# A change to a kernel

A Trainium2 kernel in raw Bass. Each change is traced through the code before it is run; then its result is given, and at the end why.

## The inputs

From the reference program:

~~~python
kernel_name = 'mk_gnn_preln_d1_gnn_r32_d316df'
_drawn_inputs = setup_inputs
def setup_inputs(seed: int=0):
    np.random.seed(seed)
    _w = jnp.asarray
    def _rec_inputs():
        import jax
        import jax.numpy as jnp
        _gk = jax.random.key(seed)
        x = -0.0009044 + 1 * jax.random.normal(jax.random.fold_in(_gk, 1), (3125, 16), jnp.float32)
        src = jax.random.randint(jax.random.fold_in(_gk, 2), (100000,), 0, 3125, jnp.int32)
        dst = jnp.minimum((3125 * jax.random.uniform(jax.random.fold_in(_gk, 3), (100000,)) ** 2.0).astype(jnp.int32), 99999)
        _o = jnp.argsort(dst, stable=True)
        src = src[_o]
        dst = dst[_o]
        edge_attr_8 = 0.000398945 + 1.00003 * jax.random.normal(jax.random.fold_in(_gk, 11), (100000, 8), jnp.float32)
        return (x, src, dst, edge_attr_8)
    x, src, dst, edge_attr_8 = _rec_inputs()
    def _L0_gnn_setup():
        import jax, jax.numpy as jnp
        import numpy as np
        N_NODES = 3125
        N_EDGES = 25000
        IN_C = 16
        OUT_C = 16
        EDGE_DIM = 8
        HIDDEN = 64
        def _layernorm(h, w, b, eps=1e-05):
            mu = jnp.mean(h, axis=-1, keepdims=True)
            var = jnp.mean(jnp.square(h - mu), axis=-1, keepdims=True)
            return (h - mu) * jax.lax.rsqrt(var + eps) * w + b
        key = jax.random.key(seed)
        ks = jax.random.split(key, 12)
        x = jax.random.normal(ks[0], (N_NODES, IN_C), dtype=jnp.float32)
        edge_index = jax.random.randint(ks[1], (2, N_EDGES), 0, N_NODES, dtype=jnp.int64)
        edge_attr = jax.random.normal(ks[2], (N_EDGES, EDGE_DIM), dtype=jnp.float32)
        s1 = 1.0 / np.sqrt(EDGE_DIM)
        s2 = 1.0 / np.sqrt(HIDDEN)
        s3 = 1.0 / np.sqrt(IN_C)
        W1 = jax.random.uniform(ks[3], (EDGE_DIM, HIDDEN), jnp.float32, -s1, s1)
        b1 = jax.random.uniform(ks[4], (HIDDEN,), jnp.float32, -s1, s1)
        W2 = jax.random.uniform(ks[5], (HIDDEN, OUT_C * IN_C), jnp.float32, -s2, s2)
        b2 = jax.random.uniform(ks[6], (OUT_C * IN_C,), jnp.float32, -s2, s2)
        root = jax.random.uniform(ks[7], (IN_C, OUT_C), jnp.float32, -s3, s3)
        bias = jnp.zeros((OUT_C,), jnp.float32)
        ln_w = jnp.ones((OUT_C,), jnp.float32)
        ln_b = jnp.zeros((OUT_C,), jnp.float32)
        return {'x': x, 'edge_index': edge_index, 'edge_attr': edge_attr, 'W1': W1, 'b1': b1, 'W2': W2, 'b2': b2, 'root': root, 'bias': bias, 'ln_w': ln_w, 'ln_b': ln_b}
    _L0_gnn_all = _L0_gnn_setup()
    _L0_gnn_in = {k: v for k, v in _L0_gnn_all.items() if k in ('W1', 'b1', 'W2', 'b2', 'root', 'bias', 'ln_w', 'ln_b')}
    del _L0_gnn_all
    return {'x': x, 'src': src, 'dst': dst, 'edge_attr_8': edge_attr_8, 'L0_gnn_W1': _L0_gnn_in['W1'], 'L0_gnn_b1': _L0_gnn_in['b1'], 'L0_gnn_W2': _L0_gnn_in['W2'], 'L0_gnn_b2': _L0_gnn_in['b2'], 'L0_gnn_root': _L0_gnn_in['root'], 'L0_gnn_bias': _L0_gnn_in['bias'], 'L0_gnn_ln_w': _L0_gnn_in['ln_w'], 'L0_gnn_ln_b': _L0_gnn_in['ln_b']}
def setup_inputs(seed=0):
    import zlib
    import numpy as np
    out = dict(_drawn_inputs(seed))
    spreads = {'L0_gnn_bias': (0.0, 0.1), 'L0_gnn_ln_w': (1.0, 0.2), 'L0_gnn_ln_b': (0.0, 0.1)}
    factors = {}
    for name, (base, spread) in spreads.items():
        noise = np.random.default_rng([zlib.crc32(name.encode()), seed]).standard_normal(out[name].shape)
        drawn = base * np.exp(spread * noise) if base else spread * noise
        out[name] = jnp.asarray(drawn.astype(out[name].dtype))
    for name, factor in factors.items():
        out[name] = (out[name] * factor).astype(out[name].dtype)
    return out
~~~

## The kernel

This version passes the check below.

~~~python
import concourse.bass as bass
from concourse import mybir
from contextlib import ExitStack
P = 128
N_NODES = 3125
N_EDGES = 100000
C = 16
ED = 8
HID = 64
HALVES = P // HID
TILES = 4
GE = TILES * P
HE = GE // HALVES
NG = -(-N_EDGES // GE)
WINS = -(-N_NODES // P)
SUMS = WINS * P
PAD_DST = SUMS
PE_TILE = TILES - 1
PAIR = 2
BUFS = 6
PAIRS = BUFS // PAIR
AHEAD = 4
SPAN = 32
MC = 2 * C + 1
BANK = 512
LOW = 256
CHUNKS = LOW // P
HIGHS = -(-N_NODES // LOW)
SCALE = 2.0 ** 13
FLOOR = -8.0
EPS = 1e-5
def gnn_layer(nc, x, edge_t, edge_src, edge_dst, pick_src, dst_rows, w1, b1, w2, b2, root, rows,
              x_table, span_table, out):
    fp32, i32, fp16, u8 = mybir.dt.float32, mybir.dt.int32, mybir.dt.float16, mybir.dt.uint8
    ALU, ACT, AX = mybir.AluOpType, mybir.ActivationFunctionType, mybir.AxisListType
    ROWS2 = NG // 2
    FULL = N_NODES // P
    REST = N_NODES - FULL * P
    KC = P // C
    CH = -(-WINS // KC)
    EROWS = 1 + HALVES * ED
    AC = C + 1
    with ExitStack() as ctx:
        def sb(name, shape, dt=fp32):
            return ctx.enter_context(nc.sbuf_tensor(name, shape, dt))
        def ps(name, shape):
            return ctx.enter_context(nc.psum_tensor(name, shape, fp32))
        def sem(name):
            return ctx.enter_context(nc.semaphore(name))
        x_in = sb("x_in", [P, WINS, C])
        xh = sb("xh", [P, WINS, C])
        xh_b = sb("xh_b", [P, WINS, C])
        sq = sb("sq", [P, WINS, C])
        cen = sb("cen", [P, WINS, C])
        root_part = sb("root_part", [P, WINS, C])
        stat = sb("stat", [P, 3, WINS])
        one = sb("one", [P, 1])
        eps = sb("eps", [P, 1])
        warm = sb("warm", [P, 1])
        row_params = sb("row_params", [P, 3, C])
        ident = sb("ident", [P, P])
        root_diag = sb("root_diag", [P, P])
        close = sb("close", [MC, AC])
        xT = sb("xT", [P, CH, P])
        node_i = sb("node_i", [P, SUMS], i32)
        dst_sb = sb("dst_sb", [ROWS2, 2, GE], i32)
        span_f = sb("span_f", [ROWS2, 2, 2], i32)
        span_w = sb("span_w", [ROWS2, 2, 2], i32)
        spans = sb("spans", [1, NG * 2], i32)
        w1_diag = sb("w1_diag", [P, P])
        w2_diag = sb("w2_diag", [P, HALVES * C * C])
        xh_scaled = sb("xh_scaled", [P, WINS, C])
        pick_hi = sb("pick_hi", [P, CHUNKS, C, HIGHS], fp16)
        pick_lo = sb("pick_lo", [P, CHUNKS, C, HIGHS], fp16)
        lower_f = sb("lower_f", [HIGHS, C, HIGHS])
        lower = sb("lower", [HIGHS, C, HIGHS], fp16)
        minus_i = sb("minus_i", [P, CHUNKS], i32)
        minus = sb("minus", [P, CHUNKS])
        tiny = sb("tiny", [P, 1])
        ea = [sb(f"ea{i}", [P, HE]) for i in range(BUFS)]
        src_ix = [sb(f"src_ix{i}", [P, TILES], i32) for i in range(BUFS)]
        dst_ix = [sb(f"dst_ix{i}", [P, TILES], i32) for i in range(BUFS)]
        mx = [sb(f"mx{i}", [P, TILES, MC]) for i in range(BUFS)]
        pick_ix = [sb(f"pick_ix{i}", [P, PAIR * P], i32) for i in range(PAIRS)]
        low_away = sb("low_away", [P, CHUNKS, PAIR * P], fp16)
        high_away = sb("high_away", [HIGHS, PAIR * P], fp16)
        low_hot = [sb(f"low_hot{i}", [P, CHUNKS, PAIR * P], fp16) for i in range(PAIRS)]
        high_hot = [sb(f"high_hot{i}", [HIGHS, PAIR * P], fp16) for i in range(PAIRS)]
        hT = [sb(f"hT{i}", [P, HE]) for i in range(2)]
        prod = [sb(f"prod{i}", [P, TILES, C, C]) for i in range(2)]
        onehot = [sb(f"onehot{i}", [P, TILES, SPAN]) for i in range(BUFS)]
        onehot_x = sb("onehot_x", [P, TILES, SPAN])
        acc = sb("acc", [MC, SUMS])
        sums = [ps(f"sums{i}", [P, BANK]) for i in range(2)]
        hps = ps("hps", [P, BANK])
        picked = ps("picked", [P, BANK])
        we = [ps(f"we{i}", [P, TILES, C * C]) for i in range(2)]
        pT = we[0][:, 0:2, :].rearrange("p t c -> p (t c)")
        closed = we[1][:, 0:2, :].rearrange("p t c -> p (t c)")[:, 0:WINS * AC]
        s_x = sem("s_x")
        s_par = sem("s_par")
        s_w = sem("s_w")
        s_dst = sem("s_dst")
        s_one = sem("s_one")
        s_fill = sem("s_fill")
        s_ones = sem("s_ones")
        s_warm = sem("s_warm")
        s_eaz = sem("s_eaz")
        s_eaf = sem("s_eaf")
        s_iota = sem("s_iota")
        s_id0 = sem("s_id0")
        s_id = sem("s_id")
        s_low = sem("s_low")
        s_byte = sem("s_byte")
        s_minus = sem("s_minus")
        s_dz = sem("s_dz")
        s_diag = sem("s_diag")
        s_close0 = sem("s_close0")
        s_close = sem("s_close")
        s_v = sem("s_v")
        s_var = sem("s_var")
        s_sd = sem("s_sd")
        s_xh = sem("s_xh")
        s_table = sem("s_table")
        s_tables = sem("s_tables")
        s_xT = sem("s_xT")
        s_xTc = sem("s_xTc")
        s_root = sem("s_root")
        s_rootc = sem("s_rootc")
        s_spanw = sem("s_spanw")
        s_spand = sem("s_spand")
        s_span = sem("s_span")
        s_ea = [sem(f"s_ea{i}") for i in range(BUFS)]
        s_src = [sem(f"s_src{i}") for i in range(BUFS)]
        s_dst_ix = [sem(f"s_dst_ix{i}") for i in range(BUFS)]
        s_gath = [sem(f"s_gath{i}") for i in range(BUFS)]
        s_pix = [sem(f"s_pix{i}") for i in range(PAIRS)]
        s_away = sem("s_away")
        s_hots = sem("s_hots")
        s_pick = sem("s_pick")
        s_sel = sem("s_sel")
        s_hps = sem("s_hps")
        s_h = sem("s_h")
        s_we = sem("s_we")
        s_prod = sem("s_prod")
        s_msg = sem("s_msg")
        s_oh = sem("s_oh")
        s_sum = sem("s_sum")
        s_ohx = sem("s_ohx")
        s_sumx = sem("s_sumx")
        s_acc = sem("s_acc")
        s_all = sem("s_all")
        s_closed = sem("s_closed")
        s_pre = sem("s_pre")
        s_act = sem("s_act")
        s_fin = sem("s_fin")
        s_out = sem("s_out")
        block = ctx.enter_context(nc.Block())
        ROUNDS = NG // BUFS
        def ahead(n, b, early, k, m):
            new = early + m if early is not None and early + m < BUFS else None
            return n + m, (b + m) % BUFS, new, k + (b + m) // BUFS
        def loop_groups(eng, step):
            for n in range(BUFS):
                step(n, n, n, 1)
            with eng.Fori(1, ROUNDS) as it:
                for b in range(BUFS):
                    step(it * BUFS + b, b, None, it + 1)
            for n in range(ROUNDS * BUFS, NG):
                step(n, n % BUFS, None, n // BUFS + 1)
        def groups_left(n):
            return NG - 1 - n if isinstance(n, int) else NG
        def first_node(eng, n):
            return eng.value_load(spans[0:1, bass.ds(2 * n, 1)], min_val=0, max_val=N_NODES - 1)
        def further_spans(eng, n):
            return eng.value_load(spans[0:1, bass.ds(2 * n + 1, 1)], min_val=0, max_val=N_NODES // SPAN)
        @block.sync
        def _(sp):
            sp.dma_start(x_in[:, :, :], x.rearrange("(w p) c -> p w c", p=P)).then_inc(s_x, 16)
            def load(n, b, early, k):
                if early is None:
                    sp.wait_ge(s_hps, n - BUFS + 1)
                sp.dma_start(ea[b][1:EROWS, :], edge_t[bass.ds(n, 1), :, :].rearrange("a f e -> (a f) e")).then_inc(s_ea[b], 16)
                if early is None:
                    sp.wait_ge(s_gath[b], 16 * PE_TILE * (k - 1))
                sp.dma_start(src_ix[b][:, :], edge_src[bass.ds(n, 1), :, :].rearrange("a p t -> (a p) t")).then_inc(s_src[b], 16)
                if early is None:
                    sp.wait_ge(s_msg, n - BUFS + 2)
                sp.dma_start(dst_ix[b][:, :], edge_dst[bass.ds(n, 1), :, :].rearrange("a p t -> (a p) t")).then_inc(s_dst_ix[b], 16)
                if b % PAIR == 0:
                    q = b // PAIR
                    if early is None:
                        sp.wait_ge(s_hots, (k - 2) * PAIRS + (q + 1))
                    sp.dma_start(pick_ix[q][:, :], pick_src[bass.ds((k - 1) * PAIRS + q, 1), :]
                                 .to_broadcast([P, PAIR * P])).then_inc(s_pix[q], 16)
            sp.wait_ge(s_eaz, BUFS)
            load(0, 0, 0, 1)
            load(1, 1, 1, 1)
            sp.wait_ge(s_xh, 1)
            sp.dma_start(x_table.rearrange("(w p) c -> p w c", p=P), xh[:, :, :]).then_inc(s_table, 16)
            load(2, 2, 2, 1)
            sp.wait_ge(s_spanw, 1)
            sp.dma_start(span_table.rearrange("(r k) -> r k", k=4), span_w[:, :, :].rearrange("r a b -> r (a b)")).then_inc(s_spand, 16)
            sp.wait_ge(s_spand, 16)
            sp.dma_start(spans[:, :], span_table.rearrange("(a k) -> a k", a=1)).then_inc(s_span, 16)
            for n in range(3, BUFS):
                load(n, n, n, 1)
            with sp.Fori(1, ROUNDS) as it:
                for b in range(BUFS):
                    load(it * BUFS + b, b, None, it + 1)
            for n in range(ROUNDS * BUFS, NG):
                load(n, n % BUFS, None, n // BUFS + 1)
            sp.wait_ge(s_table, 16)
            sp.wait_ge(s_fin, 1)
            sp.dma_start(out[0:FULL * P, :].rearrange("(w p) c -> p w c", p=P), cen[:, 0:FULL, :]).then_inc(s_out, 16)
            sp.dma_start(out[FULL * P:N_NODES, :], cen[0:REST, FULL, :]).then_inc(s_out, 16)
            sp.wait_ge(s_out, 32)
        @block.gpsimd
        def _(pool):
            for b in range(BUFS):
                nc.gpsimd.memset(ea[b][:, :], 0.0).then_inc(s_eaz, 1)
            nc.gpsimd.memset(root_diag[:, :], 0.0).then_inc(s_dz, 1)
            nc.gpsimd.memset(ident[:, :], 0.0).then_inc(s_id0, 1)
            nc.gpsimd.memset(lower_f[:, :, :], FLOOR).then_inc(s_id0, 1)
            nc.gpsimd.iota(minus_i[:, :], pattern=[[-P, CHUNKS]], base=0, channel_multiplier=-1).then_inc(s_byte, 1)
            pool.wait_ge(s_eaz, BUFS)
            for b in range(BUFS):
                nc.gpsimd.memset(ea[b][0:1, :], 1.0).then_inc(s_eaf, 1)
            pool.wait_ge(s_id0, 2)
            nc.gpsimd.affine_select(out=ident[:, :], in_=ident[:, :], compare_op=ALU.not_equal, fill=1.0,
                                    base=0, pattern=[[-1, P]], channel_multiplier=1).then_inc(s_id, 1)
            nc.gpsimd.affine_select(out=lower_f[:, :, :], in_=lower_f[:, :, :], compare_op=ALU.not_equal, fill=0.0,
                                    base=0, pattern=[[0, C], [-1, HIGHS]], channel_multiplier=1).then_inc(s_low, 1)
            nc.gpsimd.iota(node_i[:, :], pattern=[[1, SUMS]], base=0, channel_multiplier=0).then_inc(s_iota, 1)
            added = pool.alloc_register("groups_added")
            pool.reg_mov(added, 3)
            pool.wait_ge(s_table, 16)
            def gather(n, b, early, k):
                if early is None and not isinstance(n, int):
                    so_far = pool.snap(added, min_val=1, max_val=NG)
                    filled = pool.snap(16 * k)
                    pool.wait_ge(s_src[b], filled)
                    pool.wait_ge(s_pick, so_far)
                    pool.reg_add(added, added, 1)
                else:
                    pool.wait_ge(s_src[b], 16 * k)
                    if early is None:
                        pool.wait_ge(s_pick, n - BUFS + 3)
                for t in range(PE_TILE):
                    pool.indirect_dma_start(
                        out=mx[b][:, t, C + 1:MC], out_offset=None, in_=x_table,
                        in_offset=bass.IndirectOffsetOnAxis(ap=src_ix[b][:, t:t + 1], axis=0)).then_inc(s_gath[b], 16)
            loop_groups(pool, gather)
        @block.scalar
        def _(act):
            act.dma_start(dst_sb[:, :, :], dst_rows.rearrange("(r h) e -> r h e", h=2)).then_inc(s_dst, 16)
            act.wait_ge(s_one, 3)
            nc.scalar.activation(warm[:, 0:1], one[:, :], ACT.Sqrt).then_inc(s_warm, 1)
            act.wait_ge(s_var, 1)
            nc.scalar.activation(stat[:, 1, :], stat[:, 0, :], ACT.Sqrt, scale=1.0 / C, bias=eps[:, :]).then_inc(s_sd, 1)
            act.wait_ge(s_fill, 2)
            for h in range(HALVES):
                act.dma_start(w1_diag[1 + h * ED:1 + (h + 1) * ED, h * HID:(h + 1) * HID], w1).then_inc(s_w, 16)
                act.dma_start(w1_diag[0:1, h * HID:(h + 1) * HID], b1).then_inc(s_w, 16)
                act.dma_start(w2_diag[h * HID:(h + 1) * HID, h * C * C:(h + 1) * C * C], w2).then_inc(s_w, 16)
            act.wait_ge(s_dz, 1)
            for k in range(KC):
                act.dma_start(root_diag[k * C:(k + 1) * C, k * C:(k + 1) * C], root).then_inc(s_diag, 16)
            act.dma_start(row_params[:, :, :], rows).then_inc(s_par, 16)
            act.wait_ge(s_close0, 1)
            act.dma_start(close[AC:MC, 0:C], b2).then_inc(s_close, 16)
            act.wait_ge(s_minus, 1)
            def pick_hots(n, b, early, k):
                q = b // PAIR
                act.wait_ge(s_pix[q], 16 * k)
                if early is None or early >= PAIR:
                    act.wait_ge(s_hots, (k - 1) * PAIRS + q)
                byte = pick_ix[q][:, :].bitcast(u8).rearrange("p (e k) -> p k e", k=4)
                for c in range(CHUNKS):
                    nc.scalar.activation(low_away[:, c, :], byte[:, 0, :], ACT.Abs, bias=minus[:, c:c + 1])
                nc.scalar.activation(high_away[:, :], byte[0:HIGHS, 1, :], ACT.Abs, bias=minus[0:HIGHS, 0:1]).then_inc(s_away, 1)
                if early is None:
                    act.wait_ge(s_pick, n - BUFS + PAIR)
                act.wait_ge(s_away, (k - 1) * PAIRS + (q + 1))
                nc.scalar.activation(low_hot[q][:, :, :], low_away[:, :, :], ACT.Relu, bias=tiny[:, :], scale=-1.0 / SCALE)
                nc.scalar.activation(high_hot[q][:, :], high_away[:, :], ACT.Relu, bias=one[0:HIGHS, :],
                                     scale=-1.0).then_inc(s_hots, 1)
            def hidden(n, b, early, k):
                act.wait_ge(s_hps, n + 1)
                if early is None or early >= 2:
                    act.wait_ge(s_we, n - 1)
                nc.scalar.activation(hT[b % 2][:, :], hps[:, 0:HE], ACT.Silu).then_inc(s_h, 1)
            def step(n, b, early, k):
                if groups_left(n) >= 1:
                    hidden(*ahead(n, b, early, k, 1))
                if b % PAIR == 0 and groups_left(n) >= AHEAD:
                    pick_hots(*ahead(n, b, early, k, AHEAD))
            for n in range(0, AHEAD, PAIR):
                pick_hots(n, n, n, 1)
            hidden(0, 0, 0, 1)
            loop_groups(act, step)
            act.wait_ge(s_warm, 1)
            nc.scalar.activation(warm[:, 0:1], one[:, :], ACT.Sqrt).then_inc(s_warm, 1)
            act.wait_ge(s_var, 2)
            nc.scalar.activation(stat[:, 1, :], stat[:, 0, :], ACT.Sqrt, scale=1.0 / C, bias=eps[:, :]).then_inc(s_sd, 1)
            act.wait_ge(s_warm, 2)
            nc.scalar.activation(warm[:, 0:1], one[:, :], ACT.Silu).then_inc(s_warm, 1)
            act.wait_ge(s_pre, 1)
            nc.scalar.activation(sq[:, :, :], cen[:, :, :], ACT.Silu).then_inc(s_act, 1)
        @block.tensor
        def _(pe):
            pe.wait_ge(s_xh, 1)
            pe.wait_ge(s_id, 1)
            flat = xh[:, :, :].rearrange("p w c -> p (w c)")
            for k in range(CH):
                cols = min(P, WINS * C - k * P)
                nc.tensor.transpose(pT[0:cols, k * P:(k + 1) * P], flat[:, k * P:k * P + cols],
                                    ident[:, :]).then_inc(s_xT, 1)
            pe.wait_ge(s_xTc, 1)
            pe.wait_ge(s_diag, 16 * KC)
            for k in range(CH):
                cols = min(P, WINS * C - k * P)
                nc.tensor.matmul(pT[:, k * P:k * P + cols], xT[0:cols, k, :], root_diag[0:cols, 0:cols],
                                 start=True, stop=True).then_inc(s_root, 1)
            def hidden(n, b, early, k):
                pe.wait_ge(s_ea[b], 16 * k)
                if early is None or early >= 1:
                    pe.wait_ge(s_h, n)
                nc.tensor.matmul(hps[:, 0:HE], w1_diag[:, :], ea[b][:, :], start=True, stop=True).then_inc(s_hps, 1)
            def edge_matrices(n, b, early, k):
                pe.wait_ge(s_h, n + 1)
                if early is None or early >= 2:
                    pe.wait_ge(s_prod, n - 1)
                for j in range(TILES // HALVES):
                    last = nc.tensor.matmul(we[b % 2][:, HALVES * j:HALVES * (j + 1), :], hT[b % 2][:, j * P:(j + 1) * P],
                                            w2_diag[:, :], start=True, stop=True)
                last.then_inc(s_we, 1)
            def pick(n, b, early, k):
                q, at = b // PAIR, (b % PAIR) * P
                if b % PAIR == 0:
                    pe.wait_ge(s_hots, (k - 1) * PAIRS + (q + 1))
                if early is None or early >= 1:
                    pe.wait_ge(s_sel, n)
                to = picked[:, 0:C * HIGHS]
                for c in range(CHUNKS):
                    for part in (pick_hi, pick_lo):
                        nc.tensor.matmul(to, low_hot[q][:, c, at:at + P], part[:, c, :, :],
                                         start=(c == 0 and part is pick_hi), stop=False)
                nc.tensor.matmul(to, high_hot[q][:, at:at + P], lower[:, :, :], start=False, stop=True).then_inc(s_pick, 1)
            def sum_span(hot, b):
                for t in range(TILES):
                    last = nc.tensor.matmul(sums[b % 2][0:MC, 0:SPAN], mx[b][:, t, :], hot[:, t, :],
                                            start=(t == 0), stop=(t == TILES - 1))
                return last
            def scatter(n, b):
                more = further_spans(pe, n)
                pe.wait_ge(s_oh, n + 1)
                pe.wait_ge(s_msg, n + 1)
                sum_span(onehot[b], b).then_inc(s_sum, 1)
                with pe.If(more):
                    with pe.Fori(0, more):
                        pe.reg_add(done, done, 1)
                        pe.wait_ge(s_ohx, pe.snap(done, min_val=1, max_val=NG * N_NODES))
                        sum_span(onehot_x, b).then_inc(s_sumx, 1)
            pe.wait_ge(s_w, 16 * 3 * HALVES)
            pe.wait_ge(s_eaf, BUFS)
            done = pe.alloc_register("further_done")
            pe.reg_mov(done, 0)
            hidden(0, 0, 0, 1)
            pe.wait_ge(s_tables, 3)
            pick(0, 0, 0, 1)
            pe.wait_ge(s_rootc, 1)
            edge_matrices(0, 0, 0, 1)
            hidden(1, 1, 1, 1)
            pick(1, 1, 1, 1)
            pe.wait_ge(s_ones, BUFS)
            pe.wait_ge(s_span, 16)
            def step(n, b, early, k):
                left = groups_left(n)
                if left >= 1:
                    edge_matrices(*ahead(n, b, early, k, 1))
                if left >= 2:
                    hidden(*ahead(n, b, early, k, 2))
                scatter(n, b)
                if left >= 2:
                    pick(*ahead(n, b, early, k, 2))
            loop_groups(pe, step)
            pe.wait_ge(s_all, 1)
            pe.wait_ge(s_close, 16)
            for w in range(WINS):
                last = nc.tensor.matmul(closed[:, w * AC:(w + 1) * AC], acc[:, w * P:(w + 1) * P], close[:, :],
                                        start=True, stop=True)
            last.then_inc(s_closed, 1)
        @block.vector
        def _(dve):
            chain = [0]
            def link(ins):
                chain[0] += 1
                ins.then_inc(s_v, 1)
                dve.wait_ge(s_v, chain[0])
            def wide(ap, k=C):
                return ap.rearrange("p (w a) -> p w a", a=1).to_broadcast([P, WINS, k])
            def param(k):
                return row_params[:, k:k + 1, :].to_broadcast([P, WINS, C])
            def norm(dst, src, nth):
                link(nc.vector.tensor_reduce(stat[:, 0, :], src, axis=AX.X, op=ALU.add))
                link(nc.vector.scalar_tensor_tensor(dst, wide(stat[:, 0, :]), -1.0 / C, src, ALU.mult, ALU.add))
                link(nc.vector.tensor_tensor(sq[:, :, :], dst, dst, ALU.mult))
                nc.vector.tensor_reduce(stat[:, 0, :], sq[:, :, :], axis=AX.X, op=ALU.add).then_inc(s_var, 1)
                dve.wait_ge(s_sd, nth)
                link(nc.vector.reciprocal(stat[:, 2, :], stat[:, 1, :]))
            nc.vector.memset(one[:, :], 1.0).then_inc(s_one, 1)
            nc.vector.memset(eps[:, :], EPS).then_inc(s_one, 1)
            nc.vector.memset(tiny[:, :], 1.0 / SCALE).then_inc(s_one, 1)
            nc.vector.memset(w1_diag[:, :], 0.0).then_inc(s_fill, 1)
            nc.vector.memset(w2_diag[:, :], 0.0).then_inc(s_fill, 1)
            for b in range(BUFS):
                nc.vector.memset(mx[b][:, :, C:C + 1], 1.0).then_inc(s_ones, 1)
            dve.wait_ge(s_x, 16)
            norm(cen[:, :, :], x_in[:, :, :], 1)
            nc.vector.scalar_tensor_tensor(xh[:, :, :], cen[:, :, :], 0.0, wide(stat[:, 2, :]),
                                           ALU.max, ALU.mult).then_inc(s_xh, 1)
            dve.wait_ge(s_dst, 16)
            nc.vector.tensor_reduce(span_f[:, :, 0], dst_sb[:, :, :], axis=AX.X, op=ALU.min)
            link(nc.vector.tensor_reduce(span_f[:, :, 1], dst_sb[:, :, :], axis=AX.X, op=ALU.max))
            nc.vector.tensor_copy(span_w[:, :, 0], span_f[:, :, 0])
            link(nc.vector.scalar_tensor_tensor(span_f[:, :, 1], span_f[:, :, 1], float(N_NODES - 1), span_f[:, :, 0],
                                                ALU.min, ALU.subtract))
            nc.vector.tensor_scalar(span_w[:, :, 1], span_f[:, :, 1], SPAN.bit_length() - 1, None,
                                    ALU.arith_shift_right).then_inc(s_spanw, 1)
            dve.wait_ge(s_byte, 1)
            nc.vector.tensor_copy(minus[:, :], minus_i[:, :]).then_inc(s_minus, 1)
            dve.wait_ge(s_xh, 1)
            link(nc.vector.tensor_scalar(xh_scaled[:, :, :], xh[:, :, :], SCALE, None, ALU.mult))
            nc.vector.memset(pick_hi[:, :, :, :], 0.0)
            link(nc.vector.memset(pick_lo[:, :, :, :], 0.0))
            for c in range(CHUNKS):
                n_high = len(range(c, WINS, CHUNKS))
                of = xh_scaled[:, c:WINS:CHUNKS, :].rearrange("p w c -> p c w")
                link(nc.vector.tensor_copy(pick_hi[:, c, :, 0:n_high], of))
                nc.vector.tensor_tensor(pick_lo[:, c, :, 0:n_high], of, pick_hi[:, c, :, 0:n_high],
                                        ALU.subtract).then_inc(s_tables, 1)
            dve.wait_ge(s_low, 1)
            nc.vector.tensor_copy(lower[:, :, :], lower_f[:, :, :]).then_inc(s_tables, 1)
            dve.wait_ge(s_id, 1)
            nc.vector.tensor_copy(close[:, :], ident[0:MC, 0:AC]).then_inc(s_close0, 1)
            full = (WINS * C) // P
            rest = WINS * C - full * P
            dve.wait_ge(s_xT, CH)
            nc.vector.tensor_copy(xT[:, 0:full, :], pT[:, 0:full * P].rearrange("p (k n) -> p k n", n=P))
            nc.vector.tensor_copy(xT[0:rest, full, :], pT[0:rest, full * P:(full + 1) * P]).then_inc(s_xTc, 1)
            nc.vector.memset(acc[:, :], 0.0).then_inc(s_acc, 1)
            dve.wait_ge(s_root, CH)
            dve.wait_ge(s_par, 16)
            nc.vector.tensor_tensor(root_part[:, :, :], pT[:, 0:WINS * C].rearrange("p (w c) -> p w c", c=C), param(0),
                                    ALU.add).then_inc(s_rootc, 1)
            link(nc.vector.tensor_tensor(xh_b[:, :, :], xh[:, :, :], param(2), ALU.add))
            def select(n, b, early, k):
                dve.wait_ge(s_pick, n + 1)
                nc.vector.tensor_reduce(mx[b][:, PE_TILE, C + 1:MC],
                                        picked[:, 0:C * HIGHS].rearrange("p (c h) -> p c h", h=HIGHS),
                                        axis=AX.X, op=ALU.max).then_inc(s_sel, 1)
            def span_hots(hot, b, node):
                nodes = node_i[:, bass.ds(node, SPAN)].rearrange("p (a j) -> p a j", a=1).to_broadcast([P, TILES, SPAN])
                dst = dst_ix[b][:, :].rearrange("p (t a) -> p t a", a=1).to_broadcast([P, TILES, SPAN])
                return nc.vector.tensor_tensor(hot[:, :, :], nodes, dst, ALU.is_equal)
            def one_hots(n, b, early, k):
                node = first_node(dve, n)
                dve.wait_ge(s_dst_ix[b], 16 * k)
                if early is None:
                    dve.wait_ge(s_sum, n - BUFS + 1)
                span_hots(onehot[b], b, node).then_inc(s_oh, 1)
            def fold(b, node, summed, count):
                writes = dve.snap(written, min_val=1, max_val=NG * N_NODES)
                dve.wait_ge(summed, count)
                dve.wait_ge(s_acc, writes)
                nc.vector.tensor_tensor(acc[:, bass.ds(node, SPAN)], sums[b % 2][0:MC, 0:SPAN], acc[:, bass.ds(node, SPAN)],
                                        ALU.add).then_inc(s_acc, 1)
                dve.reg_add(written, written, 1)
            def collect(n, b):
                node = first_node(dve, n)
                more = further_spans(dve, n)
                fold(b, node, s_sum, n + 1)
                with dve.If(more):
                    dve.reg_mov(start, node)
                    with dve.Fori(0, more):
                        dve.reg_add(start, start, SPAN)
                        at = dve.snap(start, min_val=0, max_val=N_NODES - 1)
                        span_hots(onehot_x, b, at).then_inc(s_ohx, 1)
                        dve.reg_add(further, further, 1)
                        fold(b, at, s_sumx, dve.snap(further, min_val=1, max_val=NG * N_NODES))
            written = dve.alloc_register("acc_written")
            dve.reg_mov(written, 1)
            start = dve.alloc_register("span_start")
            further = dve.alloc_register("further_begun")
            dve.reg_mov(further, 0)
            dve.wait_ge(s_iota, 1)
            dve.wait_ge(s_span, 16)
            one_hots(0, 0, 0, 1)
            select(0, 0, 0, 1)
            def step(n, b, early, k):
                left = groups_left(n)
                dve.wait_ge(s_gath[b], 16 * PE_TILE * k)
                dve.wait_ge(s_sel, n + 1)
                dve.wait_ge(s_we, n + 1)
                xs = mx[b][:, :, C + 1:MC].rearrange("p t (a c) -> p t a c", a=1).to_broadcast([P, TILES, C, C])
                nc.vector.tensor_tensor(prod[b % 2][:, :, :, :], we[b % 2][:, :, :].rearrange("p t (o i) -> p t o i", i=C),
                                        xs, ALU.mult).then_inc(s_prod, 1)
                if left >= 1:
                    one_hots(*ahead(n, b, early, k, 1))
                if not (isinstance(n, int) and n == 0):
                    collect(n - 1, (b - 1) % BUFS)
                dve.wait_ge(s_prod, n + 1)
                nc.vector.tensor_reduce(mx[b][:, :, 0:C], prod[b % 2][:, :, :, :], axis=AX.X, op=ALU.add).then_inc(s_msg, 1)
                if left >= 1:
                    select(*ahead(n, b, early, k, 1))
            loop_groups(dve, step)
            collect(NG - 1, (NG - 1) % BUFS)
            dve.drain().then_inc(s_all, 1)
            dve.wait_ge(s_closed, 1)
            by_node = closed.rearrange("p (w c) -> p w c", c=AC)
            link(nc.vector.tensor_scalar(stat[:, 0, :], by_node[:, :, C], 1.0, None, ALU.max))
            link(nc.vector.reciprocal(stat[:, 2, :], stat[:, 0, :]))
            link(nc.vector.tensor_tensor(cen[:, :, :], by_node[:, :, 0:C], wide(stat[:, 2, :]), ALU.mult))
            link(nc.vector.tensor_tensor(root_part[:, :, :], cen[:, :, :], root_part[:, :, :], ALU.add))
            norm(cen[:, :, :], root_part[:, :, :], 2)
            link(nc.vector.tensor_tensor(cen[:, :, :], cen[:, :, :], wide(stat[:, 2, :]), ALU.mult))
            link(nc.vector.tensor_tensor(cen[:, :, :], cen[:, :, :], param(1), ALU.mult))
            nc.vector.tensor_tensor(cen[:, :, :], cen[:, :, :], xh_b[:, :, :], ALU.add).then_inc(s_pre, 1)
            dve.wait_ge(s_act, 1)
            nc.vector.tensor_tensor(cen[:, :, :], sq[:, :, :], x_in[:, :, :], ALU.add).then_inc(s_fin, 1)
def kernel(x, src, dst, edge_attr_8, L0_gnn_W1, L0_gnn_b1, L0_gnn_W2, L0_gnn_b2, L0_gnn_root, L0_gnn_bias,
           L0_gnn_ln_w, L0_gnn_ln_b):
    import numpy as np
    import concourse.bacc as bacc
    from concourse.bass_utils import run_bass_kernel_spmd as run
    pad = NG * GE - N_EDGES
    src_p = np.pad(np.asarray(src), (0, pad)).reshape(NG, TILES, P)
    dst_p = np.pad(np.asarray(dst), (0, pad), constant_values=PAD_DST).reshape(NG, TILES, P)
    ea_p = np.pad(np.asarray(edge_attr_8), ((0, pad), (0, 0))).reshape(NG, TILES // HALVES, HALVES, P, ED)
    arrays = {
        "x": np.pad(np.asarray(x), ((0, WINS * P - N_NODES), (0, 0))),
        "edge_t": ea_p.transpose(0, 2, 4, 1, 3).reshape(NG, HALVES * ED, HE),
        "edge_src": src_p.transpose(0, 2, 1),
        "edge_dst": dst_p.transpose(0, 2, 1),
        "pick_src": src_p[:, PE_TILE].reshape(NG // PAIR, PAIR * P),
        "dst_rows": dst_p.reshape(NG, GE),
        "w1": np.asarray(L0_gnn_W1),
        "b1": np.asarray(L0_gnn_b1)[None, :],
        "w2": np.asarray(L0_gnn_W2).reshape(HID, C, C).transpose(0, 2, 1).reshape(HID, C * C),
        "b2": np.asarray(L0_gnn_b2).reshape(C, C),
        "root": np.asarray(L0_gnn_root),
        "rows": np.broadcast_to(np.stack([np.asarray(L0_gnn_bias), np.asarray(L0_gnn_ln_w), np.asarray(L0_gnn_ln_b)]),
                                (P, 3, C)),
    }
    arrays = {k: np.ascontiguousarray(v) for k, v in arrays.items()}
    nc = bacc.Bacc("TRN2", target_bir_lowering=False, num_devices=1)
    aps = {k: nc.dram_tensor(k, v.shape, mybir.dt.from_np(v.dtype), kind="ExternalInput").ap() for k, v in arrays.items()}
    x_table = nc.dram_tensor("x_table", (WINS * P, C), mybir.dt.float32, kind="Internal").ap()
    span_table = nc.dram_tensor("span_table", (NG * 2,), mybir.dt.int32, kind="Internal").ap()
    out = nc.dram_tensor("out", (N_NODES, C), mybir.dt.float32, kind="ExternalOutput").ap()
    gnn_layer(nc, x_table=x_table, span_table=span_table, out=out, **aps)
    return run(nc, [arrays], core_ids=[0]).results[0]["out"]
~~~

## The check

Each version is built for the chip and then run in the instruction-level simulator with its race detector on. The run must end, and the outputs must be finite and agree with the reference within bounds. A version can fail by a data race, a semaphore race, a deadlock, NaN or inf, wrong values, a read of memory that it has not written, or a refusal by the build. The simulator fills memory that was never written with NaN and refuses most reads of bytes that still belong to an earlier tile.

## Change 1, to the kernel above

~~~diff
--- before.py
+++ after.py
@@ -33,7 +33,7 @@
               x_table, span_table, out):
     fp32, i32, fp16, u8 = mybir.dt.float32, mybir.dt.int32, mybir.dt.float16, mybir.dt.uint8
     ALU, ACT, AX = mybir.AluOpType, mybir.ActivationFunctionType, mybir.AxisListType
-    ROWS2 = NG // 2
+    PAIRS_ALL = NG // PAIR
     FULL = N_NODES // P
     REST = N_NODES - FULL * P
     KC = P // C
@@ -63,9 +63,9 @@
         close = sb("close", [MC, AC])
         xT = sb("xT", [P, CH, P])
         node_i = sb("node_i", [P, SUMS], i32)
-        dst_sb = sb("dst_sb", [ROWS2, 2, GE], i32)
-        span_f = sb("span_f", [ROWS2, 2, 2], i32)
-        span_w = sb("span_w", [ROWS2, 2, 2], i32)
+        dst_sb = sb("dst_sb", [PAIRS_ALL, 2, GE], i32)
+        span_f = sb("span_f", [PAIRS_ALL, 2, 2], i32)
+        span_w = sb("span_w", [PAIRS_ALL, 2, PAIR], i32)
         spans = sb("spans", [1, NG * 2], i32)
         w1_diag = sb("w1_diag", [P, P])
         w2_diag = sb("w2_diag", [P, HALVES * C * C])
@@ -149,6 +149,8 @@
         s_ohx = sem("s_ohx")
         s_sumx = sem("s_sumx")
         s_acc = sem("s_acc")
+        s_accx = sem("s_accx")
+        s_settled = sem("s_settled")
         s_all = sem("s_all")
         s_closed = sem("s_closed")
         s_pre = sem("s_pre")
@@ -170,10 +172,10 @@
                 step(n, n % BUFS, None, n // BUFS + 1)
         def groups_left(n):
             return NG - 1 - n if isinstance(n, int) else NG
-        def first_node(eng, n):
-            return eng.value_load(spans[0:1, bass.ds(2 * n, 1)], min_val=0, max_val=N_NODES - 1)
-        def further_spans(eng, n):
-            return eng.value_load(spans[0:1, bass.ds(2 * n + 1, 1)], min_val=0, max_val=N_NODES // SPAN)
+        def as_node(eng, register):
+            return eng.snap(register, min_val=0, max_val=N_NODES - 1)
+        def as_count(eng, register):
+            return eng.snap(register, min_val=0, max_val=N_NODES // SPAN)
         @block.sync
         def _(sp):
             sp.dma_start(x_in[:, :, :], x.rearrange("(w p) c -> p w c", p=P)).then_inc(s_x, 16)
@@ -185,7 +187,7 @@
                     sp.wait_ge(s_gath[b], 16 * PE_TILE * (k - 1))
                 sp.dma_start(src_ix[b][:, :], edge_src[bass.ds(n, 1), :, :].rearrange("a p t -> (a p) t")).then_inc(s_src[b], 16)
                 if early is None:
-                    sp.wait_ge(s_msg, n - BUFS + 2)
+                    sp.wait_ge(s_prod, n - BUFS + 4 - b % PAIR)
                 sp.dma_start(dst_ix[b][:, :], edge_dst[bass.ds(n, 1), :, :].rearrange("a p t -> (a p) t")).then_inc(s_dst_ix[b], 16)
                 if b % PAIR == 0:
                     q = b // PAIR
@@ -233,19 +235,19 @@
                                     base=0, pattern=[[0, C], [-1, HIGHS]], channel_multiplier=1).then_inc(s_low, 1)
             nc.gpsimd.iota(node_i[:, :], pattern=[[1, SUMS]], base=0, channel_multiplier=0).then_inc(s_iota, 1)
             added = pool.alloc_register("groups_added")
-            pool.reg_mov(added, 3)
+            pool.reg_mov(added, 4)
             pool.wait_ge(s_table, 16)
             def gather(n, b, early, k):
                 if early is None and not isinstance(n, int):
-                    so_far = pool.snap(added, min_val=1, max_val=NG)
+                    so_far = pool.snap(pool.snap(added, min_val=1, max_val=NG) - b % PAIR)
                     filled = pool.snap(16 * k)
                     pool.wait_ge(s_src[b], filled)
-                    pool.wait_ge(s_pick, so_far)
+                    pool.wait_ge(s_we, so_far)
                     pool.reg_add(added, added, 1)
                 else:
                     pool.wait_ge(s_src[b], 16 * k)
                     if early is None:
-                        pool.wait_ge(s_pick, n - BUFS + 3)
+                        pool.wait_ge(s_we, n - BUFS + 4 - b % PAIR)
                 for t in range(PE_TILE):
                     pool.indirect_dma_start(
                         out=mx[b][:, t, C + 1:MC], out_offset=None, in_=x_table,
@@ -347,21 +349,26 @@
                         nc.tensor.matmul(to, low_hot[q][:, c, at:at + P], part[:, c, :, :],
                                          start=(c == 0 and part is pick_hi), stop=False)
                 nc.tensor.matmul(to, high_hot[q][:, at:at + P], lower[:, :, :], start=False, stop=True).then_inc(s_pick, 1)
-            def sum_span(hot, b):
+            def sum_span(hot, b, bank=None):
+                bank = b % 2 if bank is None else bank
                 for t in range(TILES):
-                    last = nc.tensor.matmul(sums[b % 2][0:MC, 0:SPAN], mx[b][:, t, :], hot[:, t, :],
+                    last = nc.tensor.matmul(sums[bank][0:MC, 0:SPAN], mx[b][:, t, :], hot[:, t, :],
                                             start=(t == 0), stop=(t == TILES - 1))
                 return last
             def scatter(n, b):
-                more = further_spans(pe, n)
-                pe.wait_ge(s_oh, n + 1)
                 pe.wait_ge(s_msg, n + 1)
                 sum_span(onehot[b], b).then_inc(s_sum, 1)
-                with pe.If(more):
-                    with pe.Fori(0, more):
-                        pe.reg_add(done, done, 1)
-                        pe.wait_ge(s_ohx, pe.snap(done, min_val=1, max_val=NG * N_NODES))
-                        sum_span(onehot_x, b).then_inc(s_sumx, 1)
+            more = [pe.alloc_register(f"more{i}") for i in range(PAIR)]
+            def load_pair(n, b, k):
+                pe.reg_load(more, spans[0:1, bass.ds(((k - 1) * PAIRS + b // PAIR) * 2 * PAIR + PAIR, PAIR)])
+            def scatter_further(n, b):
+                with pe.If(as_count(pe, more[0]) + as_count(pe, more[1])):
+                    for i in range(PAIR):
+                        with pe.If(as_count(pe, more[i])):
+                            with pe.Fori(0, as_count(pe, more[i])):
+                                pe.reg_add(done, done, 1)
+                                pe.wait_ge(s_ohx, pe.snap(done, min_val=1, max_val=NG * N_NODES))
+                                sum_span(onehot_x, (b - 1 + i) % BUFS, 0).then_inc(s_sumx, 1)
             pe.wait_ge(s_w, 16 * 3 * HALVES)
             pe.wait_ge(s_eaf, BUFS)
             done = pe.alloc_register("further_done")
@@ -381,9 +388,13 @@
                     edge_matrices(*ahead(n, b, early, k, 1))
                 if left >= 2:
                     hidden(*ahead(n, b, early, k, 2))
+                if b % PAIR == 0:
+                    load_pair(n, b, k)
                 scatter(n, b)
                 if left >= 2:
                     pick(*ahead(n, b, early, k, 2))
+                if b % PAIR == PAIR - 1:
+                    scatter_further(n, b)
             loop_groups(pe, step)
             pe.wait_ge(s_all, 1)
             pe.wait_ge(s_close, 16)
@@ -423,10 +434,10 @@
             dve.wait_ge(s_dst, 16)
             nc.vector.tensor_reduce(span_f[:, :, 0], dst_sb[:, :, :], axis=AX.X, op=ALU.min)
             link(nc.vector.tensor_reduce(span_f[:, :, 1], dst_sb[:, :, :], axis=AX.X, op=ALU.max))
-            nc.vector.tensor_copy(span_w[:, :, 0], span_f[:, :, 0])
+            nc.vector.tensor_copy(span_w[:, 0, :], span_f[:, :, 0])
             link(nc.vector.scalar_tensor_tensor(span_f[:, :, 1], span_f[:, :, 1], float(N_NODES - 1), span_f[:, :, 0],
                                                 ALU.min, ALU.subtract))
-            nc.vector.tensor_scalar(span_w[:, :, 1], span_f[:, :, 1], SPAN.bit_length() - 1, None,
+            nc.vector.tensor_scalar(span_w[:, 1, :], span_f[:, :, 1], SPAN.bit_length() - 1, None,
                                     ALU.arith_shift_right).then_inc(s_spanw, 1)
             dve.wait_ge(s_byte, 1)
             nc.vector.tensor_copy(minus[:, :], minus_i[:, :]).then_inc(s_minus, 1)
@@ -464,38 +475,46 @@
                 nodes = node_i[:, bass.ds(node, SPAN)].rearrange("p (a j) -> p a j", a=1).to_broadcast([P, TILES, SPAN])
                 dst = dst_ix[b][:, :].rearrange("p (t a) -> p t a", a=1).to_broadcast([P, TILES, SPAN])
                 return nc.vector.tensor_tensor(hot[:, :, :], nodes, dst, ALU.is_equal)
+            node = [dve.alloc_register(f"node{i}") for i in range(BUFS)]
+            more = [dve.alloc_register(f"more{i}") for i in range(BUFS)]
+            start = dve.alloc_register("span_start")
+            further = dve.alloc_register("further_done")
+            dve.reg_mov(further, 0)
+            def load_pair(n, b, early, k):
+                dve.reg_load(node[b:b + PAIR] + more[b:b + PAIR],
+                             spans[0:1, bass.ds(((k - 1) * PAIRS + b // PAIR) * 2 * PAIR, 2 * PAIR)])
             def one_hots(n, b, early, k):
-                node = first_node(dve, n)
                 dve.wait_ge(s_dst_ix[b], 16 * k)
                 if early is None:
                     dve.wait_ge(s_sum, n - BUFS + 1)
-                span_hots(onehot[b], b, node).then_inc(s_oh, 1)
-            def fold(b, node, summed, count):
-                writes = dve.snap(written, min_val=1, max_val=NG * N_NODES)
-                dve.wait_ge(summed, count)
-                dve.wait_ge(s_acc, writes)
-                nc.vector.tensor_tensor(acc[:, bass.ds(node, SPAN)], sums[b % 2][0:MC, 0:SPAN], acc[:, bass.ds(node, SPAN)],
-                                        ALU.add).then_inc(s_acc, 1)
-                dve.reg_add(written, written, 1)
-            def collect(n, b):
-                node = first_node(dve, n)
-                more = further_spans(dve, n)
-                fold(b, node, s_sum, n + 1)
-                with dve.If(more):
-                    dve.reg_mov(start, node)
-                    with dve.Fori(0, more):
-                        dve.reg_add(start, start, SPAN)
-                        at = dve.snap(start, min_val=0, max_val=N_NODES - 1)
-                        span_hots(onehot_x, b, at).then_inc(s_ohx, 1)
-                        dve.reg_add(further, further, 1)
-                        fold(b, at, s_sumx, dve.snap(further, min_val=1, max_val=NG * N_NODES))
-            written = dve.alloc_register("acc_written")
-            dve.reg_mov(written, 1)
-            start = dve.alloc_register("span_start")
-            further = dve.alloc_register("further_begun")
-            dve.reg_mov(further, 0)
+                span_hots(onehot[b], b, as_node(dve, node[b])).then_inc(s_oh, 1)
+            def fold(bank, at):
+                return nc.vector.tensor_tensor(acc[:, bass.ds(at, SPAN)], sums[bank][0:MC, 0:SPAN],
+                                               acc[:, bass.ds(at, SPAN)], ALU.add)
+            def fold_first(n, b):
+                dve.wait_ge(s_acc, n + 1)
+                dve.wait_ge(s_sum, n + 1)
+                fold(b % 2, as_node(dve, node[b])).then_inc(s_acc, 1)
+            def fold_further(n, b):
+                before = (b - 1) % BUFS
+                with dve.If(as_count(dve, more[before]) + as_count(dve, more[b])):
+                    for i in (before, b):
+                        with dve.If(as_count(dve, more[i])):
+                            dve.reg_mov(start, node[i])
+                            with dve.Fori(0, as_count(dve, more[i])):
+                                dve.reg_add(start, start, SPAN)
+                                span_hots(onehot_x, i, as_node(dve, start)).then_inc(s_ohx, 1)
+                                dve.reg_add(further, further, 1)
+                                count = dve.snap(further, min_val=1, max_val=NG * N_NODES)
+                                folded = dve.snap(n + 2)
+                                dve.wait_ge(s_sumx, count)
+                                dve.wait_ge(s_acc, folded)
+                                fold(0, as_node(dve, start)).then_inc(s_accx, 1)
+                                dve.wait_ge(s_accx, count)
+                                dve.sem_inc(s_settled, 1)
             dve.wait_ge(s_iota, 1)
             dve.wait_ge(s_span, 16)
+            load_pair(0, 0, 0, 1)
             one_hots(0, 0, 0, 1)
             select(0, 0, 0, 1)
             def step(n, b, early, k):
@@ -507,15 +526,20 @@
                 nc.vector.tensor_tensor(prod[b % 2][:, :, :, :], we[b % 2][:, :, :].rearrange("p t (o i) -> p t o i", i=C),
                                         xs, ALU.mult).then_inc(s_prod, 1)
                 if left >= 1:
+                    select(*ahead(n, b, early, k, 1))
                     one_hots(*ahead(n, b, early, k, 1))
                 if not (isinstance(n, int) and n == 0):
-                    collect(n - 1, (b - 1) % BUFS)
+                    fold_first(n - 1, (b - 1) % BUFS)
                 dve.wait_ge(s_prod, n + 1)
                 nc.vector.tensor_reduce(mx[b][:, :, 0:C], prod[b % 2][:, :, :, :], axis=AX.X, op=ALU.add).then_inc(s_msg, 1)
-                if left >= 1:
-                    select(*ahead(n, b, early, k, 1))
+                if b % PAIR == 0:
+                    if left >= PAIR:
+                        load_pair(*ahead(n, b, early, k, PAIR))
+                    if not (isinstance(n, int) and n == 0):
+                        fold_further(n - 1, (b - 1) % BUFS)
             loop_groups(dve, step)
-            collect(NG - 1, (NG - 1) % BUFS)
+            fold_first(NG - 1, (NG - 1) % BUFS)
+            fold_further(NG - 1, (NG - 1) % BUFS)
             dve.drain().then_inc(s_all, 1)
             dve.wait_ge(s_closed, 1)
             by_node = closed.rearrange("p (w c) -> p w c", c=AC)
~~~

### Trace

1. Hunks. (a) `span_w` becomes [98, 2, PAIR]: first nodes, then counts, per pair. (b) New `s_accx`, `s_settled`. (c) `as_node` and `as_count` snap registers. (d) The `dst_ix` reload waits on `s_prod`. (e) The gather into `mx[b]` waits on `s_we`, and `added` starts at 4. (f) PE `scatter` loses the `s_oh` wait; `load_pair` and `scatter_further` are new, with further sums in `sums[0]`. (g) The `span_w` writes are transposed. (h) DVE gains per-buffer registers `node` and `more`, plus `fold_first` and `fold_further`. (i) The DVE step moves `select` ahead of `one_hots` and adds pair work at even b.

2. Constants: NG = 196, ROUNDS = 32, loop n = 6..191, tail 192..195.

3. Layout. Row r of `span_w` is [node 2r, node 2r+1, more 2r, more 2r+1], four words as `k=4` expects. The pair index (k−1)·3 + b//2 equals n/2: n = 6 gives k = 2 and pair 3; n = 194 gives k = 33, b = 2 and pair 97, words 388..391 of 392. DVE loads all four words in that order, PE the last two. Both engines wait on `s_span` first.

4. Are the registers loaded before use and kept long enough? `load_pair(0)` fills 0 and 1, and even step n loads pair n+2. `one_hots(n+1)` in step 1 needs `node[2]`, loaded at the end of step 0. Step n overwrites slots (b+2)%6 and (b+3)%6, which held groups n−4 and n−3. `fold_further(n−1)` uses n−2 and n−1, so the slots are disjoint. On PE, `more` is loaded at even n and read at the end of n+1.

5. Deadlock? PE step n issues edge(n+1), hidden(n+2), scatter(n), pick(n+2), then further at odd n. DVE step n issues prod(n), select(n+1), one_hots(n+1), fold_first(n−1), msg(n), then further at even n. Take pair (0,1): PE's further work, at the end of step 1, waits on `s_ohx`, which DVE raises at the end of step 2. DVE step 2 needs `s_we` ≥ 3 (edge(2), PE step 1), `s_pick` ≥ 4 (pick(3), PE step 1, ahead of the further block) and `s_sum` ≥ 2 (PE step 1). pick(3) needs `s_sel` ≥ 3, from select(2) in DVE step 1; this is where the move of `select` matters. No cycle forms here.

6. Reload of `dst_ix[b]` for group n, with g = n−6. For even g the wait is `s_prod` ≥ g+4, which is prod(g+3). For odd g it is g+3, prod(g+2). Both name the DVE step right after the pair's further work. Does the load arrive in time? one_hots(n) runs in step g+5, later than prod(g+3). The same queue then loads `ea` for n+1 = g+7, needed in PE step g+5, and prod(g+3) needs only PE step g+2. The further `span_hots` read of `dst_ix` completed before `s_ohx`, `s_sumx` and the DVE wait, all ahead of prod(g+3). The hazard is closed.

7. Gather into `mx[b]`. In the loop, n = 6 has `added` = 4 and b = 0, so the wait is 4 = n−2. At n = 7 it is 5−1 = 4, matching the integer form 7−6+4−1. The value 4 is edge(3), issued in PE step 2, after scatter(0), scatter(1) and the further sums. The Trainium skill, PSUM — Partial Sum Buffer, states that matmuls start and complete in program order, so those reads of `mx` are done. The DVE read of `mx` by prod(g) precedes msg(g), which scatter(g) waited for. Gather 6 is needed only at DVE step 6.

8. `onehot[b]` without the `s_oh` wait. `span_hots(onehot[b], ...)` writes group n in DVE step n−1. PE now waits only on `s_msg` ≥ n+1. Is that write known complete? msg(n) waits on `s_prod` ≥ n+1, and prod(n) is a later instruction on the same engine than one_hots(n). The order therefore rests on the vector queue's order, carried through later completions. The Trainium skill, PSUM — Partial Sum Buffer, calls that queue strict FIFO. Two later completions and several instructions lie between the write and the read, and the unchanged pair of copies into `xT` with a single `s_xTc` increment rests on the same property. `s_oh` now has no waiter, which is harmless.

9. `sums[b % 2]` reuse. scatter(n) overwrites the bank that fold_first(n−2) read in DVE step n−1. It waits for msg(n), which is later in the same queue. For further sums into `sums[0]` in pair (0,1): fold_first(0) reads the bank in step 1, and the `s_ohx` increment comes at the end of step 2. fold_first(1) reads `sums[1]`, a different bank. A second span's `span_hots` is issued only after `wait_ge(s_accx, count)`, so the previous fold has finished. scatter(2) overwrites `sums[0]` after msg(2). msg(2) is issued in step 2 before `fold_further(1)`, so this one needs following.

10. Run pair (0,1) with a further span. PE finishes the last `sum_span(onehot_x, ..., 0)`, which increments `s_sumx`, and enters step 2. edge(3) waits on `s_h` ≥ 4 and `s_prod` ≥ 2, both obtainable without the fold: hidden(3) was issued in step 1. hidden(4) waits on `s_ea` and `s_h`. scatter(2) waits on `s_msg` ≥ 3, already met, because DVE issued msg(2) ahead of the further block. scatter(2) then writes `sums[2 % 2]` = `sums[0]` with `start=True`. Meanwhile DVE's `fold(0, ...)` reads `sums[0]` after `s_sumx`. Does anything make PE wait for that read? PE never waits on `s_accx`, and `s_settled` is incremented but waited on by no engine. Before the change, `collect(n − 1)` came ahead of msg(n), which ordered the fold before the next use of that bank. That ordering is gone. The DVE read and the TensorE write of one bank are unordered.

11. Does the block execute? It needs max − min ≥ 32 within a group. With dst = 3125·u², the density near the top is about 100000/6250 = 16 edges per node, so 512 edges span about 32·sqrt(d/3125) nodes. Near the top that is 31 to 32 nodes, with noise of about 1.4 nodes, so some late groups may reach 32. The last group is padded with 3200: min(3200, 3124) minus its first node gives about 10 for 160 edges, so there are no further spans there. Group 194 and its neighbours average about 31.6 nodes, and groups at 95 % of the edges about 30.4. The difference max − min sits near that width, so reaching 32 in at least one of the last ten to twenty groups is very likely. A span in pair (194,195) alone has no following scatter and would be safe. Any pair up to (192,193) exposes the race.

12. Remaining places. `acc`: fold_first waits on `s_acc` ≥ n+1, further folds wait on `s_acc` ≥ n+2 and on `s_accx`, so the writes are chained. `onehot_x` is rewritten only after `s_sumx`. Each of the counters has a single incrementing engine. The register budget and the list form of `reg_load` belong to builder code that is not printed.

13. Weighing. No deadlock, index error or uninitialised read was found. The fault is scatter(n+1) writing `sums[0]` while the last further fold of the preceding pair reads it, with no wait between them. It depends on the data producing a further span before the last pair, which step 11 makes likely. A wrong sum could follow, but the unordered PSUM access is met first. The forecast is a data race.

Verdict before the run: it fails with a data race (chance of passing: 17 in 100).

### Result

The version failed with a data race.

~~~text
PsumBankConflict: PSUM bank conflict (core 0): PE WRITE(sums0) and the earlier DVE READ(sums0) both use PSUM bank 0, partitions 0-31, and nothing orders them: the earlier instruction is DVE instruction #965 and engine PE is only synchronized with DVE instructions through #964.
Prior Instruction I-2352 : DVE TensorTensor out=[dt.float32@acc_set:R[DVE_tmp_2355][[3200, 33], [1, 32]]] in=[dt.float32@sums0_set:[[512, 33], [1, 32]], dt.float32@acc_set:R[DVE_tmp_2355][[3200, 33], [1, 32]]] op=AluOpType.add  update:S[s_accx]++1
Current Instruction I-1271 :  PE Matmult wait:S[s_msg]>=R[PE_tmp_1170] out=[dt.float32@sums0_set:[[512, 33], [1, 32]]] in=[dt.float32@onehot4_set:[[128, 128], [1, 32]], dt.float32@mx4_set:[[132, 128], [1, 33]]] start_tensor_calc=True stop_tensor_calc=False tile_size=(128, 64) tile_position=(0, 0) 
~~~

## Trying a fix

Step 10 found this fault: PE I-1271, scatter on `onehot4` and `mx4`, overwrites `sums0` while DVE #965 (I-2352), a further fold raising `s_accx`, reads it; PE knows DVE only through #964. PE must wait for each further fold's `s_accx` count before leaving that span.

~~~diff
--- before.py
+++ after.py
@@ -368,6 +368,8 @@
                             with pe.Fori(0, as_count(pe, more[i])):
                                 pe.reg_add(done, done, 1)
-                                pe.wait_ge(s_ohx, pe.snap(done, min_val=1, max_val=NG * N_NODES))
+                                count = pe.snap(done, min_val=1, max_val=NG * N_NODES)
+                                pe.wait_ge(s_ohx, count)
                                 sum_span(onehot_x, (b - 1 + i) % BUFS, 0).then_inc(s_sumx, 1)
+                                pe.wait_ge(s_accx, count)
             pe.wait_ge(s_w, 16 * 3 * HALVES)
             pe.wait_ge(s_eaf, BUFS)
~~~

`done` on PE and `further` on DVE count the same spans, so the wait covers the very fold that reads `sums[0]`, and scatter comes after it. The fold needs only `s_sumx` and an `s_acc` count that `fold_first` supplies earlier, so no cycle forms. The next `s_accx` increment follows DVE's own wait for the last. The remaining risk is a fault that this one hid, such as in the register loads or the tail; the trace's walk leaves little of it. Chance of passing: 88 in 100.

The patched version passed the check.

The run confirms that waiting on `s_accx` closes the conflict and brings no deadlock; the patched version was not run on a chip. The patch cures the fault, but gives up overlap: PE holds back the next step's `edge_matrices` and `hidden`, which leave `sums[0]` alone, until the fold is done. Only the last further fold of a pair needs the wait: each earlier one is already followed by DVE's own wait on `s_accx` before the next `s_ohx` increment. By the code, a wait just before the next even `scatter` would keep that overlap; it was not run. `s_settled` still has no waiter.

## Why change 1 failed

The rule is in the message and in the Trainium skill, PSUM — Partial Sum Buffer: two engines on one bank and quadrant need an ordering. In the original kernel, `collect(n - 1, ...)` preceded the `s_msg` increment that the bank's next `scatter` awaited.

On a chip, an overlap gives a collision error with wrong reads, by that page, and a late fold adds the wrong group's sums. Whether the timing gets there is not run.

The trace in hindsight. Step 5's aside that the move of `select` matters there is not borne out: select(2) falls in DVE step 1, ahead of the further block of step 2, at its old place as well. Step 10 decided the case, after step 9 flagged `sums[0]`.

Step 11 was an estimate from the input distribution. The message settles it: the `s_accx` update shows that the block ran, and `mx4` with a register wait places the `scatter` inside the loop at b = 4. Step 12 left the register budget and the list form of `reg_load` to unprinted builder code; the version built and ran. Step 8 rested on vector queue order and on an unchanged pair of copies. The patched version also lacks the `s_oh` wait and passed, which settles that doubt for the simulator only.

To carry over. When a PSUM read is moved to after the increment that the bank's next matmul waits on, find that next writer and check that a wait on it, or on an instruction ahead of it on its engine, can be met only after the read is done. Do this for data-dependent branches too, and check both banks when a rare path borrows a fixed one of an alternating pair.
